# A change to a kernel

A Trainium2 kernel in raw Bass for eight cores. Each change is traced through the code before it is run; then its result is given, and at the end why.

## The inputs

From the reference program:

~~~python
kernel_name = 'mk_recurrent_d1_jaxref_1024_83c431'
def setup_inputs(seed: int = 0):
    np.random.seed(seed)
    _w = jnp.asarray
    def _L0_attn_setup():
        import jax, jax.numpy as jnp
        import numpy as np
        D_MODEL = 1024
        NHEAD = 16
        HEAD_DIM = D_MODEL // NHEAD
        WINDOW = 128
        BATCH = 2
        SEQ = 4096
        def _sliding_window_attention(q, k, v, window):
            B, H, S, D = q.shape
            W = window
            nc = S // W
            qc = q.reshape(B, H, nc, W, D)
            kb = k.reshape(B, H, nc, W, D)
            vb = v.reshape(B, H, nc, W, D)
            kprev = jnp.pad(kb, ((0, 0), (0, 0), (1, 0), (0, 0), (0, 0)))[:, :, :-1]
            vprev = jnp.pad(vb, ((0, 0), (0, 0), (1, 0), (0, 0), (0, 0)))[:, :, :-1]
            k2 = jnp.concatenate([kprev, kb], axis=3)
            v2 = jnp.concatenate([vprev, vb], axis=3)
            scores = jnp.einsum('bhcid,bhcjd->bhcij', qc, k2) / jnp.sqrt(jnp.asarray(D, dtype=q.dtype))
            i = jnp.arange(W)[:, None]
            j = jnp.arange(2 * W)[None, :]
            band = (j >= i + 1) & (j <= i + W)
            c = jnp.arange(nc)[:, None, None]
            valid = band[None] & ((c > 0) | (j[None] >= W))
            neg_inf = jnp.asarray(-jnp.inf, dtype=scores.dtype)
            scores = jnp.where(valid[None, None], scores, neg_inf)
            attn = jax.nn.softmax(scores, axis=-1)
            out = jnp.einsum('bhcij,bhcjd->bhcid', attn, v2)
            return out.reshape(B, H, S, D)
        key = jax.random.key(seed)
        kx, kq, kk, kv, ko = jax.random.split(key, 5)
        scale = 0.02
        return {'x': jax.random.normal(kx, (BATCH, SEQ, D_MODEL), dtype=jnp.float32), 'Wq': jax.random.normal(kq, (D_MODEL, D_MODEL), dtype=jnp.float32) * scale, 'Wk': jax.random.normal(kk, (D_MODEL, D_MODEL), dtype=jnp.float32) * scale, 'Wv': jax.random.normal(kv, (D_MODEL, D_MODEL), dtype=jnp.float32) * scale, 'Wo': jax.random.normal(ko, (D_MODEL, D_MODEL), dtype=jnp.float32) * scale}
    _L0_attn_in = _L0_attn_setup()
    def _L0_ffn_setup():
        import jax, jax.numpy as jnp
        import numpy as np
        INT8_MAX = 127.0
        def _absmax_scale(x, axes):
            amax = jnp.max(jnp.abs(x), axis=axes, keepdims=True)
            return jnp.maximum(amax, 1e-12) / INT8_MAX
        key = jax.random.key(seed)
        k1, k2 = jax.random.split(key)
        lhs = jax.random.normal(k1, (4, 8192, 1024), dtype=jnp.float32)
        rhs = jax.random.normal(k2, (1024, 1024), dtype=jnp.float32)
        return {'lhs': lhs, 'rhs': rhs}
    _L0_ffn_in = _L0_ffn_setup()
    _d = {
        "L0_attn_x": _L0_attn_in["x"],
        "L0_attn_Wq": _L0_attn_in["Wq"],
        "L0_attn_Wk": _L0_attn_in["Wk"],
        "L0_attn_Wv": _L0_attn_in["Wv"],
        "L0_attn_Wo": _L0_attn_in["Wo"],
        "L0_ffn_rhs": _L0_ffn_in["rhs"],
    }
    _x0 = _d["L0_attn_x"]
    _d["L0_attn_x"] = jax.random.normal(jax.random.fold_in(jax.random.key(seed), 1), (16, 2048, 1024), dtype=_x0.dtype)
    del _x0
    return _d
~~~

## The kernel

This version passes the check below. Parts that the changes do not touch are left out, as marked.

~~~python
import numpy as np
import ml_dtypes
import concourse.bass as bass
import concourse.mybir as mybir
from concourse.bass_utils import run_bass_kernel_spmd
from contextlib import ExitStack
F32 = mybir.dt.float32
BF16 = mybir.dt.bfloat16
AF = mybir.ActivationFunctionType
ALU = mybir.AluOpType
AX = mybir.AxisListType
MAGIC = 12582912.0
NC = 32
NSEQ = 16
D = 1024
VW = 16 * 65
# ... lines 17 to 23 stand in the diff
        self.named = named if named is not None else {}
        self.emit = named is not None
    def add(self, sem, n, tag):
        c = self.count.get(sem, 0) + n
# ... lines 28 to 61 stand in the diff
    x_h = dram("x", [NC * 128, D], F32)
# ... lines 63 to 75 stand in the diff
        qrhs = sb("qrhs", 8192, BF16)
        xs = [sb(f"xs{i}", 1024, F32) for i in range(XS)]
        xr = [sb(f"xr{i}", 1024, F32) for i in range(XR)]
        xnr = [sb(f"xnr{i}", 1024, BF16) for i in range(2)]
        qlr = [sb(f"qlr{i}", 1024, BF16) for i in range(2)]
        xnt = [sb(f"xnt{i}", 2048, BF16) for i in range(2)]
        qlt = [sb(f"qlt{i}", 1024, BF16) for i in range(QLR)]
        qt = [sb(f"qt{i}", 2048, BF16) for i in range(2)]
        kt = [sb(f"kt{i}", 2048, BF16) for i in range(2)]
        vv = [sb(f"vv{i}", VW, BF16) for i in range(VR)]
# ... lines 86 to 109 stand in the diff
        tok = [Tokens()]
        def op(fn, sem=None, tag=None, n=1):
            if tok[0].emit:
                i = fn()
                if sem is not None:
                    i.then_inc(S[sem], n)
            if sem is not None:
                tok[0].add(sem, n, tag)
        def need(eng, sem, tag):
            if tok[0].emit:
                eng.wait_ge(S[sem], tok[0].named[(sem, tag)])
        def landed(eng, sem, nth):
            if tok[0].emit:
                eng.wait_ge(S[sem], 16 * (nth + 1))
        def own(eng, sem):
            if tok[0].emit:
                eng.wait_ge(S[sem], tok[0].count[sem])
        def col(c, k, n=1):
            b = (c % NSM) * SMW + k
# ... lines 129 to 136 stand in the diff
            op(lambda: sync.dma_start(xs[c % XS][:], x_h[c * 128:(c + 1) * 128, :]), f"lx{c % XS}", c, 16)
        def load_xr(sync, c):
            if c >= XR:
                landed(sync, f"st{c % XR}", c // XR - 1)
            elif c < 3:
                need(sync, "v", ("rcast", 7))
# ... lines 143 to 150 stand in the diff
            need(sync, "v", ("ql", c))
            if c >= QLR:
                need(sync, "t", ("F", c - QLR, 1))
            op(lambda: sync.dma_start_transpose(view(qlt[c % QLR], 0, (128, 8), (1, 128)),
# ... lines 155 to 226 stand in the diff
            need(v, "a", ("cen", c))
            op(lambda: v.reduce_max(col(c, AMAX), xs[c % XS][:], AX.X, apply_absolute_value=True), "v")
            need(v, "p", ("rstd", c))
            own(v, "v")
            op(lambda: v.tensor_scalar(col(c, MX), col(c, AMAX), col(c, RSTD), 1e-12, ALU.mult, ALU.max), "v")
            own(v, "v")
            op(lambda: v.reciprocal(col(c, REC), col(c, MX)), "v")
            op(lambda: v.tensor_scalar_mul(col(c, LSH), col(c, MX), 0.5 / 127.0), "v", ("lsh", c))
            own(v, "v")
            op(lambda: v.tensor_scalar(col(c, SQN), col(c, REC), -127.0, col(c, RSTD), ALU.mult, ALU.mult),
# ... lines 237 to 244 stand in the diff
            e = ee[b]
            if c % NSEQ:
                a = view(e, 0, (256, 4), (1, 256))
                m = view(mask, 0, (0, 4), (1, 256))
            else:
                a = view(e, 128, (256, 4), (1, 128))
                m = view(mask, 128, (0, 4), (1, 128))
            op(lambda: v.tensor_tensor(a, a, m, ALU.mult), "v", ("mask", c, b))
        def norm(v, c, b):
            need(v, "t", ("A", c, b))
# ... lines 255 to 263 stand in the diff
            own(v, "v")
            op(lambda: v.tensor_tensor(view(ao[c % 2], b * 256, (64, 4), (1, 64)), view(p, 0, (66, 4), (1, 64)),
                                       bass.AP(sm, C_RS + 4 * (b % 2), [[192, 128], [1, 4], [0, 64]]), ALU.mult),
# ... lines 267 to 306 stand in the diff
            for i in range(VR):
                op(lambda i=i: v.memset(view(vv[i], 64, (65, 16)), 1.0), "v", ("ones", i))
            bn(v, 0)
# ... lines 310 to 368 stand in the diff
            op(lambda: a.activation(xs[c % XS][:], xs[c % XS][:], AF.Identity, scale=-1.0, bias=col(c, MEAN)),
               "a", ("cen", c))
        def qp(a, c):
            need(a, "v", ("sq", c))
# ... lines 373 to 386 stand in the diff
                need(a, "v", ("ones", c))
            op(lambda: a.copy(view(vv[c % VR], h * 8 * 65, (65, 8), (1, 64)),
                              view(pj[bank["V", c, h]], 0, (64, 8), (1, 64))), "a", ("ev", "V", c, h))
        def ex(a, c, b):
            need(a, "t", ("S", c, b))
            if c:
                need(a, "t", ("A", c - 1, b))
            if c % NSEQ:
                o, i = ee[b][:], psc[:]
            else:
                o, i = view(ee[b], 128, (256, 4), (1, 128)), view(psc, 128, (256, 4), (1, 128))
            op(lambda: a.activation(o, i, AF.Exp, scale=0.125), "a", ("exp", c, b))
        def th(a, c, h):
            need(a, "v", ("ev", "F", c, h))
# ... lines 401 to 467 stand in the diff
                        p[:, m * 256:(m + 1) * 256],
                        w[:, kc * 1024 + (2 * j + m) * 128:kc * 1024 + (2 * j + m + 1) * 128],
                        xnt[i % 2][:, kc * 256:(kc + 1) * 256],
                        start=(kc == 0 and m == 0), stop=(kc == 7), skip_group_check=True)) for m in range(2)]
            else:
                src, off, step, w = {"V": (xnt[(i // 2) % 2], (i % 2) * 128, 256, wv), "F": (qlt[i % QLR], 0, 128, qrhs),
                                     "O": (aot[i % 2], 0, 128, wo)}[k]
                for kc in range(8):
# ... lines 476 to 508 stand in the diff
                need(t, "a", ("exp", c, b - 1))
# ... lines 510 to 516 stand in the diff
            s, o = c // 2, (c % 2) * 128
            todo = []
# ... lines 519 to 531 left out
        def pe_av(t, c, b):
# ... lines 533 to 540 left out
            todo = []
            for n in range(4):
# ... lines 543 to 548 left out
                if both:
                    todo.append(lambda out=out, e0=e0, vp=vp: t.matmul(out, e[:, e0:e0 + 128], vp,
                                                                      start=True, stop=False))
                todo.append(lambda out=out, e0=e0, vc=vc, both=both: t.matmul(
# ... lines 553 to 577 stand in the diff
                need(p, "v", ("const", 0))
            nh = sm[:, C_NHALF:C_NHALF + 1]
            op(lambda: p.tensor_scalar(col(c, VE), col(c, VAR), 1e-5, 1.0, ALU.add, ALU.mult), "p")
            own(p, "p")
            op(lambda: p.tensor_tensor(col(c, Y0), col(c, VE), nh, ALU.pow), "p")
# ... lines 583 to 587 left out
            op(lambda: p.tensor_scalar(col(c, YT), col(c, YT), -0.5, 1.5, ALU.mult, ALU.add), "p")
            own(p, "p")
            op(lambda: p.tensor_tensor(col(c, RSTD), col(c, YT), col(c, Y0), ALU.mult), "p", ("rstd", c))
        def add(p, c, h):
            need(p, "v", ("ev", "O", c, h))
# ... lines 593 to 621 stand in the diff
        tok[0] = Tokens(tok[0].named)
# ... lines 623 to 639 left out
def kernel(L0_attn_x, L0_attn_Wq, L0_attn_Wk, L0_attn_Wv, L0_attn_Wo, L0_ffn_rhs):
    x = np.ascontiguousarray(np.asarray(L0_attn_x, dtype=np.float32)).reshape(8, NC * 128, D)
    tr = lambda w: np.ascontiguousarray(np.asarray(w, dtype=np.float32).T)
    bf = ml_dtypes.bfloat16
    jj = np.arange(128)[:, None]
    ii = np.arange(128)[None, :]
    shared = {
# ... lines 647 to 654 stand in the diff
    in_maps = [{"x": x[i], **shared} for i in range(8)]
    res = run_bass_kernel_spmd(_NC_CACHE[0], in_maps, core_ids=list(range(8)))
    out = np.stack([np.asarray(r["y"]) for r in res.results], axis=0)
    return out.reshape(16, 2048, 1024).astype(np.float32)
~~~

## The check

Each version is built for the chip and then run in the instruction-level simulator with its race detector on. The run must end, and the outputs must be finite and agree with the reference within bounds. A version can fail by a data race, a semaphore race, a deadlock, NaN or inf, wrong values, a read of memory that it has not written, or a refusal by the build. The simulator fills memory that was never written with NaN and refuses most reads of bytes that still belong to an earlier tile.

## Change 1, to the kernel above

~~~diff
--- before.py
+++ after.py
@@ -17,7 +17,8 @@
 XS, XR, QLR, VR, NSM = 4, 3, 6, 6, 6
 MEAN, VAR, VE, Y0, YT, RSTD, AMAX, MX, LSH, REC, SQN, BNS = 0, 1, 2, 3, 4, 5, 6, 7, 8, 9, 10, 12
 SMW = 24
-C_MAGIC, C_NMAGIC, C_NHALF, C_RST, C_RAM, C_RSC, C_RS = 144, 145, 146, 148, 156, 164, 176
+C_MAGIC, C_NHALF, C_RST, C_RAM, C_RSC, C_RS = 144, 146, 148, 156, 164, 176
+NPRE, NTL = 6, 4
 class Tokens:
     def __init__(self, named=None):
         self.count = {}
@@ -28,34 +29,55 @@
         self.count[sem] = c
         if tag is not None:
             self.named[(sem, tag)] = c
+def halves(k, *idx):
+    return [(k, i, h) for i in idx for h in range(2)]
+def slot_gaps(c):
+    s = c // 2
+    x = [("KQ"[c % 2 == 0], s + 1, g) for g in range(4)]
+    v, f, o = halves("V", c + 2), halves("F", c), halves("O", c - 1)
+    if c == 0:
+        return [[g] + halves("TR", i) for i, g in enumerate(halves("V", 4, 5))]
+    if c == 1:
+        return [halves("TR", 4, 5), halves("TR", 6, 7) + halves("F", 0)[:1], halves("F", 0, 1)[1:3], f[1:]]
+    if c == 2:
+        o0 = halves("O", 0)
+        return [x[:2], x[2:] + o0[:1], o0[1:] + o[:1], o[1:] + f]
+    if c == 3:
+        return [x[:2], x[2:], f[:1], f[1:] + o]
+    if c == NC - 2:
+        return [f[:1], f[1:], o[:1], o[1:]]
+    if c == NC - 1:
+        return [f[:1], f[1:], o[:1] + [("TA", c, 0)], o[1:] + [("TA", c, 1)]]
+    return [x[:2], x[2:] + v[:1], v[1:] + f[:1], f[1:] + o]
 def pe_order():
-    out = [("G", [("Q", 0, g) for g in range(4)])]
-    out += [("G", [("Q", 1, g)]) for g in range(4)]
-    out += [("G", [("K", 0, g) for g in range(4)])]
-    out += [("G", [("K", 1, g)]) for g in range(4)]
-    out += [("G", [("V", c, h) for c in (0, 1) for h in range(2)])]
-    out += [("G", [("V", c, h)]) for c in (2, 3) for h in range(2)]
-    out.append(("RS",))
+    one = lambda gs: [("G", [g], range(8)) for g in gs]
+    ks = lambda k, s: [(k, s, g) for g in range(4)]
+    out = one(halves("TX", 0, 1))
+    out += [("G", ks("Q", 0), range(5))] + one(halves("TX", 2)) + [("G", ks("Q", 0), range(5, 7))]
+    out += one(halves("TX", 3)) + [("G", ks("Q", 0), range(7, 8))]
+    out += one(ks("Q", 1)) + one(halves("TL", 0))
+    out += [("G", ks("K", 0), range(8))]
+    out += one(ks("K", 1)) + one(halves("TL", 1, 2))
+    out += [("G", halves("V", 0, 1), range(8))] + one(halves("TX", 4) + halves("V", 2))
+    out += one(halves("TX", 5) + halves("TL", 3) + halves("V", 3))
     for c in range(NC):
-        s = c // 2
-        x = [("G", [("KQ"[c % 2 == 0], s + 1, g)]) for g in range(4)]
-        v = [("G", [("V", c + 2, h)]) for h in range(2)]
-        f = [("G", [("F", c, h)]) for h in range(2)]
-        o = [("G", [("O", c - 1, h)]) for h in range(2)] if c else []
-        if s == 0 or s == NC // 2 - 1:
-            gaps = [o[:1], o[1:], f[:1], f[1:]]
-        else:
-            gaps = [x[:2], x[2:] + v[:1], v[1:] + f[:1], f[1:] + o]
-        for b in range(4):
+        for b, gap in enumerate(slot_gaps(c)):
             out.append(("S", c, b))
             if b:
                 out.append(("A", c, b - 1))
             elif c:
                 out.append(("A", c - 1, 3))
-            out += gaps[b]
-    out.append(("A", NC - 1, 3))
-    out += [("G", [("O", NC - 1, h)]) for h in range(2)]
+            out += one(gap)
+    last = halves("O", NC - 1)
+    out += [("A", NC - 1, 3)] + one([("TA", NC - 1, 2)])
+    out += [("G", [g], range(6)) for g in last] + one([("TA", NC - 1, 3)])
+    out += [("G", [g], range(6, 8)) for g in last]
     return out
+def evacuator(g):
+    k, i, h = g
+    if k in ("TX", "TL", "TR"):
+        return "av"[h == 0]
+    return "v" if k in "FO" else "a"
 def build():
     nc = bass.Bass("TRN2", target_bir_lowering=False)
     dram = lambda n, shp, dt, k="ExternalInput": nc.dram_tensor(n, shp, dt, kind=k).ap()
@@ -63,13 +85,18 @@
     w_hs = [dram(n, [D, D], F32) for n in ("wqt", "wkt", "wvt", "wot")]
     rhst_h = dram("rhst", [D, D], F32)
     mask_h = dram("mask", [128, 256], BF16)
-    ident_h = dram("ident", [128, 128], F32)
-    sel_h = dram("sel", [8, 1024], F32)
+    ident_h = dram("ident", [128, 128], BF16)
+    rs_h = dram("rs_scratch", [D], F32, "Internal")
     y_h = dram("y", [NC * 128, D], F32, "ExternalOutput")
     order = pe_order()
-    groups = [g for o in order if o[0] == "G" for g in o[1]]
-    bank = {g: i % 4 for i, g in enumerate(groups)}
-    before = {g: groups[i - 4] for i, g in enumerate(groups) if i >= 4}
+    groups = list(dict.fromkeys(g for o in order if o[0] == "G" for g in o[1]))
+    early = [g for g in groups if g[0] in ("TX", "TL")]
+    bank, before = {}, {}
+    for r, gs in enumerate(([g for g in groups if g not in early], early)):
+        for i, g in enumerate(gs):
+            bank[g] = 4 * r + i % 4
+            if i >= 4:
+                before[g] = gs[i - 4]
     with ExitStack() as es:
         sb = lambda n, cols, dt: es.enter_context(nc.sbuf_tensor(n, [128, cols], dt))
         wq, wk, wv, wo = [sb(n, 8192, BF16) for n in ("wq", "wk", "wv", "wo")]
@@ -86,24 +113,23 @@
         ee = [sb(f"ee{i}", 1024, BF16) for i in range(4)]
         ao = [sb(f"ao{i}", 1024, BF16) for i in range(2)]
         aot = [sb(f"aot{i}", 1024, BF16) for i in range(2)]
-        zz = [sb(f"zz{i}", 512, F32) for i in range(2)]
+        zb, tb = sb("zz", 1024, F32), sb("tt", 1024, F32)
+        zz, tt = [[t[:, h * 512:(h + 1) * 512] for h in range(2)] for t in (zb, tb)]
         gg = [sb(f"gg{i}", 1024, F32) for i in range(2)]
-        tt = [sb(f"tt{i}", 512, F32) for i in range(2)]
         rsb = sb("rsb", 1024, F32)
         mask = sb("mask_s", 256, BF16)
-        ident = sb("ident_s", 128, F32)
+        ident = sb("ident_s", 128, BF16)
         sm = sb("sm", 192, F32)
-        rsrow = es.enter_context(nc.sbuf_tensor("rsrow", [8, 128], F32))
-        sel = es.enter_context(nc.sbuf_tensor("sel_s", [8, 1024], F32))
         ps = lambda n, cols: es.enter_context(nc.psum_tensor(n, [128, cols], F32))
         pj = [ps(f"pj{i}", 512) for i in range(4)]
         psc = ps("psc", 1024)
         pav = [ps(f"pav{i}", 512) for i in range(2)]
-        names = ["t", "a", "v", "p", "lm", "li", "lsel"] + [f"trs{i}" for i in range(4)]
+        banks = [p[:] for p in pj + pav] + [psc[:, 0:512], psc[:, 512:1024]]
+        names = ["t", "a", "v", "p", "lm", "li", "rsw", "rsr", "stl"]
         names += [f"w{w}{k}" for w in "qkvo" for k in range(8)]
         names += [f"lx{i}" for i in range(XS)] + [f"lr{i}" for i in range(XR)] + [f"st{i}" for i in range(XR)]
         names += [f"{n}{i}" for n in ("txn", "tql", "tao") for i in range(2)]
-        names += [f"rh{i}" for i in range(5)]
+        names += [f"rh{i}" for i in range(7)]
         S = {n: es.enter_context(nc.semaphore("s_" + n)) for n in names}
         nc.const_aps.register(F32, MAGIC, sm[:, C_MAGIC:C_MAGIC + 1])
         block = es.enter_context(nc.Block())
@@ -129,8 +155,10 @@
             return sm[:, b:b + n]
         def view(t, off, *dims):
             return bass.AP(t, off, [[t.shape[1], 128]] + [list(d) for d in dims])
-        stage = [xr[0], xr[1], xr[2], gg[0], gg[1]]
-        rst_bf = [ao[0], ao[1], aot[0], aot[1]]
+        stage = [xr[0], xr[1], xr[2], gg[0], gg[1], zb, tb]
+        rst_bf = [aot[0], aot[1], ao[1]]
+        def emptied(eng, g):
+            need(eng, evacuator(g), ("ev",) + g)
         def load_x(sync, c):
             if c >= XS:
                 need(sync, "v", ("ql", c - XS))
@@ -143,8 +171,9 @@
             op(lambda: sync.dma_start(xr[c % XR][:], x_h[c * 128:(c + 1) * 128, :]), f"lr{c % XR}", c, 16)
         def t_xn(sync, c):
             need(sync, "v", ("xn", c))
-            if c >= 4:
-                need(sync, "t", ("V", 2 * (c // 2 - 2) + 1, 1))
+            sp = c // 2 - 2
+            need(sync, "t", ("V", 2 * sp + 1, 1))
+            need(sync, "t", ("K", sp, 3))
             o = view(xnt[(c // 2) % 2], (c % 2) * 128, (256, 8), (1, 128))
             op(lambda: sync.dma_start_transpose(o, view(xnr[c % 2], 0, (128, 8), (1, 128))), f"txn{c % 2}", c, 16)
         def t_ql(sync, c):
@@ -155,72 +184,87 @@
                                                 view(qlr[c % 2], 0, (128, 8), (1, 128))), f"tql{c % 2}", c, 16)
         def t_ao(sync, c):
             need(sync, "v", ("norm", c, 3))
-            if c >= 2:
-                need(sync, "t", ("O", c - 2, 1))
-            elif c == 0:
-                for r in range(4):
-                    landed(sync, f"trs{r}", 1)
+            need(sync, "t", ("O", c - 2, 1) if c >= 2 else ("TR", 6 + c, 1))
             op(lambda: sync.dma_start_transpose(view(aot[c % 2], 0, (128, 8), (1, 128)),
                                                 view(ao[c % 2], 0, (128, 8), (1, 128))), f"tao{c % 2}", c, 16)
         def store(sync, c):
             need(sync, "p", ("add", c, 1))
             op(lambda: sync.dma_start(y_h[c * 128:(c + 1) * 128, :], xr[c % XR][:]), f"st{c % XR}", c, 16)
+        def store_last(sync):
+            c = NC - 1
+            for h, sem in enumerate((f"st{c % XR}", "stl")):
+                need(sync, "pv"[h], ("add", c, h))
+                op(lambda h=h: sync.dma_start(y_h[c * 128:(c + 1) * 128, h * 512:(h + 1) * 512],
+                                              xr[c % XR][:, h * 512:(h + 1) * 512]), sem, c, 16)
         def load_rh(sync, i):
-            if i >= 5:
-                need(sync, "v", ("rcast", i - 5))
-            op(lambda: sync.dma_start(stage[i % 5][:], rhst_h[i * 128:(i + 1) * 128, :]), f"rh{i % 5}", i, 16)
-        def t_rh(sync, i):
-            need(sync, "v", ("rcast", i))
-            o = view(qrhs, i * 128, (1024, 8), (1, 128))
-            op(lambda: sync.dma_start_transpose(o, view(rst_bf[i % 4], 0, (128, 8), (1, 128))), f"trs{i % 4}", i, 16)
+            if i >= 7:
+                need(sync, "v", ("rcast", i - 7))
+            op(lambda: sync.dma_start(stage[i % 7][:], rhst_h[i * 128:(i + 1) * 128, :]), f"rh{i % 7}", i, 16)
+        def load_rs(sync):
+            need(sync, "v", ("rsc", 6))
+            op(lambda: sync.dma_start(bass.AP(rs_h.tensor, 0, [[1, 128], [128, 8]]), sm[:, C_RST:C_RST + 8],
+                                       allow_slow_non_contiguous=True), "rsw", 0, 16)
+            landed(sync, "rsw", 0)
+            op(lambda: sync.dma_start(rsb[:], bass.AP(rs_h.tensor, 0, [[0, 128], [1, 1024]])), "rsr", 0, 16)
         def emit_sync(sync):
-            load_x(sync, 0)
-            load_x(sync, 1)
-            op(lambda: sync.dma_start(mask[:], mask_h[:]), "lm", 0, 16)
-            load_x(sync, 2)
-            load_x(sync, 3)
-            op(lambda: sync.dma_start(ident[:], ident_h[:]), "li", 0, 16)
-            op(lambda: sync.dma_start(sel[:], sel_h[:]), "lsel", 0, 16)
-            for c in range(2):
-                t_xn(sync, c)
-            t_xn(sync, 2)
-            t_ql(sync, 0)
-            t_xn(sync, 3)
-            t_ql(sync, 1)
-            for i in range(5):
+            for c in range(6):
+                load_x(sync, c)
+            landed(sync, "wv4", 0)
+            for i in range(8):
                 load_rh(sync, i)
-            t_ql(sync, 2)
-            t_ql(sync, 3)
-            load_x(sync, 4)
-            for i in range(8):
-                t_rh(sync, i)
-                if i < 3:
-                    load_rh(sync, i + 5)
-            for c in range(NC + 1):
+            t_ql(sync, 4)
+            t_ql(sync, 5)
+            load_x(sync, 6)
+            load_rs(sync)
+            for c in range(NC):
                 if c:
                     t_ao(sync, c - 1)
-                if c + 5 < NC:
+                if 2 <= c < NC - 5:
                     load_x(sync, c + 5)
                 if c:
                     load_xr(sync, c - 1)
                 if c >= 2:
                     store(sync, c - 2)
-                if c + 4 < NC:
+                if 2 <= c < NC - 4:
                     t_xn(sync, c + 4)
                     t_ql(sync, c + 4)
-            store(sync, NC - 1)
+            load_xr(sync, NC - 1)
+            store(sync, NC - 2)
+            store_last(sync)
             for i in range(XR):
                 landed(sync, f"st{i}", (NC - 1 - i) // XR)
+            landed(sync, "stl", 0)
         def bn(v, c):
             landed(v, f"lx{c % XS}", c // XS)
             for h in range(2):
                 op(lambda h=h: v.bn_stats(col(c, BNS + 6 * h, 6), xs[c % XS][:, h * 512:(h + 1) * 512]), "v")
             own(v, "v")
             op(lambda: v.bn_aggr(col(c, MEAN, 2), col(c, BNS, 12)), "v", ("bn", c))
+        def ev_t(eng, g):
+            k, i, h = g
+            need(eng, "t", g)
+            if k == "TX":
+                if i >= 4:
+                    need(eng, "t", ("V", 2 * (i // 2 - 2) + 1, 1))
+                dst = view(xnt[(i // 2) % 2], (i % 2) * 128 + h * 1024, (256, 4), (1, 128))
+            elif k == "TL":
+                dst = view(qlt[i % QLR], h * 512, (128, 4), (1, 128))
+            elif k == "TR":
+                dst = view(qrhs, i * 128 + h * 4096, (1024, 4), (1, 128))
+            else:
+                dst = view(aot[i % 2], h * 256, (128, 2), (1, 128))
+            n = 256 if k == "TA" else 512
+            src = banks[bank[g]][:, 0:n // 2].bitcast(BF16).rearrange("p (k t) -> p k t", t=128)
+            if evacuator(g) == "v":
+                op(lambda: eng.tensor_copy(dst, src), "v", ("ev",) + g)
+            else:
+                op(lambda: eng.copy(dst, src), "a", ("ev",) + g)
         def xn(v, c):
             need(v, "p", ("rstd", c))
-            if c >= 2:
-                landed(v, f"txn{c % 2}", c // 2 - 1)
+            if 2 <= c < NPRE + 2:
+                need(v, "t", ("TX", c - 2, 1))
+            elif c >= 2:
+                landed(v, f"txn{c % 2}", (c - 2 - NPRE) // 2)
             op(lambda: v.tensor_scalar(xnr[c % 2][:], xs[c % XS][:], col(c, MEAN), col(c, RSTD),
                                        ALU.subtract, ALU.mult), "v", ("xn", c))
         def amax(v, c):
@@ -237,8 +281,10 @@
                "v", ("sq", c))
         def ql(v, c):
             need(v, "a", ("qp", c))
-            if c >= 2:
-                landed(v, f"tql{c % 2}", c // 2 - 1)
+            if 2 <= c < NTL + 2:
+                need(v, "t", ("TL", c - 2, 1))
+            elif c >= 2:
+                landed(v, f"tql{c % 2}", (c - 2 - NTL) // 2)
             op(lambda: v.tensor_scalar(qlr[c % 2][:], xs[c % XS][:], -MAGIC, None, ALU.add), "v", ("ql", c))
         def msk(v, c, b):
             need(v, "a", ("exp", c, b))
@@ -255,9 +301,8 @@
             if b == 0:
                 if c >= 2:
                     landed(v, f"tao{c % 2}", c // 2 - 1)
-                elif c == 0:
-                    for r in range(4):
-                        landed(v, f"trs{r}", 1)
+                elif c == 1:
+                    need(v, "t", ("TR", 5, 1))
             p = pav[b % 2]
             rc = sm[:, C_RS + 4 * (b % 2):C_RS + 4 * (b % 2) + 4]
             op(lambda: v.reciprocal(rc, view(p, 64, (66, 4))), "v")
@@ -267,40 +312,54 @@
                "v", ("norm", c, b))
         def zev(v, c, h):
             need(v, "t", ("F", c, h))
-            op(lambda: v.scalar_tensor_tensor(zz[h][:], pj[bank["F", c, h]][:], col(c, LSH),
+            landed(v, "rsr", 0)
+            op(lambda: v.scalar_tensor_tensor(zz[h], banks[bank["F", c, h]], col(c, LSH),
                                               rsb[:, h * 512:(h + 1) * 512], ALU.mult, ALU.mult),
                "v", ("ev", "F", c, h))
         def gate(v, c, h):
             need(v, "a", ("tanh", c, h))
             g = gg[c % 2][:, h * 512:(h + 1) * 512]
-            op(lambda: v.scalar_tensor_tensor(g, g, 1.0, zz[h][:], ALU.add, ALU.mult), "v", ("g", c, h))
+            op(lambda: v.scalar_tensor_tensor(g, g, 1.0, zz[h], ALU.add, ALU.mult), "v", ("g", c, h))
         def t1(v, c, h):
             need(v, "t", ("O", c, h))
             need(v, "v", ("g", c, h))
             if c:
                 need(v, "p", ("add", c - 1, h))
-            op(lambda: v.tensor_tensor(tt[h][:], pj[bank["O", c, h]][:], gg[c % 2][:, h * 512:(h + 1) * 512],
+            op(lambda: v.tensor_tensor(tt[h], banks[bank["O", c, h]], gg[c % 2][:, h * 512:(h + 1) * 512],
                                        ALU.mult), "v", ("ev", "O", c, h))
+        def add_last(v):
+            c = NC - 1
+            landed(v, f"lr{c % XR}", c // XR)
+            own(v, "v")
+            r = xr[c % XR][:, 512:1024]
+            op(lambda: v.tensor_tensor(r, tt[1], r, ALU.add), "v", ("add", c, 1))
         def rabs(v, i):
-            landed(v, f"rh{i % 5}", i // 5)
-            op(lambda: v.reduce_max(sm[:, C_RAM + i:C_RAM + i + 1], stage[i % 5][:], AX.X,
+            landed(v, f"rh{i % 7}", i // 7)
+            op(lambda: v.reduce_max(sm[:, C_RAM + i:C_RAM + i + 1], stage[i % 7][:], AX.X,
                                     apply_absolute_value=True), "v")
-            own(v, "v")
-            op(lambda: v.tensor_scalar(sm[:, C_RAM + i:C_RAM + i + 1], sm[:, C_RAM + i:C_RAM + i + 1], 1e-12, None,
-                                       ALU.max), "v")
-            own(v, "v")
-            op(lambda: v.reciprocal(sm[:, C_RSC + i:C_RSC + i + 1], sm[:, C_RAM + i:C_RAM + i + 1]), "v")
-            op(lambda: v.tensor_scalar_mul(sm[:, C_RST + i:C_RST + i + 1], sm[:, C_RAM + i:C_RAM + i + 1],
-                                           1.0 / 127.0), "v")
-            own(v, "v")
-            op(lambda: v.tensor_scalar_mul(sm[:, C_RSC + i:C_RSC + i + 1], sm[:, C_RSC + i:C_RSC + i + 1], 127.0),
-               "v", ("rsc", i))
+        def rscale(v, i):
+            ram, rsc, rst = [sm[:, o + i:o + i + 2] for o in (C_RAM, C_RSC, C_RST)]
+            own(v, "v")
+            op(lambda: v.tensor_scalar(ram, ram, 1e-12, None, ALU.max), "v")
+            own(v, "v")
+            op(lambda: v.reciprocal(rsc, ram), "v")
+            op(lambda: v.tensor_scalar_mul(rst, ram, 1.0 / 127.0), "v")
+            own(v, "v")
+            op(lambda: v.tensor_scalar_mul(rsc, rsc, 127.0), "v", ("rsc", i))
         def rcast(v, i):
             need(v, "a", ("rq", i))
-            if i >= 4:
-                landed(v, f"trs{i % 4}", 0)
-            op(lambda: v.tensor_scalar(rst_bf[i % 4][:], stage[i % 5][:], -MAGIC, None, ALU.add),
+            if i >= 3:
+                need(v, "t", ("TR", i - 3, 1))
+            op(lambda: v.tensor_scalar(rst_bf[i % 3][:], stage[i % 7][:], -MAGIC, None, ALU.add),
                "v", ("rcast", i))
+        def evac_v(v, g):
+            k, i, h = g
+            if k == "F":
+                zev(v, i, h)
+            elif k == "O":
+                t1(v, i, h)
+            elif evacuator(g) == "v":
+                ev_t(v, g)
         def emit_vector(v):
             op(lambda: v.memset(sm[:, C_MAGIC:C_MAGIC + 1], MAGIC), "v")
             op(lambda: v.memset(sm[:, C_NHALF:C_NHALF + 1], -0.5), "v", ("const", 0))
@@ -310,59 +369,85 @@
             bn(v, 1)
             xn(v, 0)
             xn(v, 1)
+            evac_v(v, ("TX", 0, 0))
+            evac_v(v, ("TX", 1, 0))
             bn(v, 2)
             amax(v, 0)
             xn(v, 2)
             bn(v, 3)
             amax(v, 1)
             xn(v, 3)
+            evac_v(v, ("TX", 2, 0))
+            evac_v(v, ("TX", 3, 0))
             ql(v, 0)
             amax(v, 2)
             ql(v, 1)
             amax(v, 3)
+            evac_v(v, ("TL", 0, 0))
             ql(v, 2)
+            bn(v, 4)
+            bn(v, 5)
+            xn(v, 4)
+            xn(v, 5)
+            amax(v, 4)
+            amax(v, 5)
+            evac_v(v, ("TL", 1, 0))
+            evac_v(v, ("TL", 2, 0))
             ql(v, 3)
-            for i in range(9):
-                if i < 8:
-                    rabs(v, i)
-                if i:
-                    rcast(v, i - 1)
-            need(v, "t", ("rst", 0))
-            op(lambda: v.tensor_copy(rsrow[:], pav[0][0:8, 0:128]), "v", ("rsrow", 0))
-            need(v, "t", ("rsb", 0))
-            op(lambda: v.tensor_copy(rsb[:], psc[:]), "v", ("rsb", 0))
+            ql(v, 4)
+            rabs(v, 0)
+            evac_v(v, ("TX", 4, 0))
+            rabs(v, 1)
+            rscale(v, 0)
+            evac_v(v, ("TX", 5, 0))
+            evac_v(v, ("TL", 3, 0))
+            ql(v, 5)
+            rabs(v, 2)
+            rcast(v, 0)
+            rabs(v, 3)
+            rcast(v, 1)
+            rscale(v, 2)
+            extra = {(0, 0): [(rcast, 2)], (0, 1): [(rabs, 4), (rabs, 5), (rscale, 4), (rcast, 3)],
+                     (0, 2): [(rabs, 6), (rcast, 4)], (0, 3): [(rabs, 7), (rscale, 6), (rcast, 5)],
+                     (1, 0): [(rcast, 6), (evac_v, ("TR", 4, 0)), (rcast, 7)]}
+            held, gates = None, []
             for c in range(NC):
-                ln = c + 4 < NC
-                if c >= 2:
-                    t1(v, c - 2, 1)
-                if c:
-                    norm(v, c - 1, 3)
-                msk(v, c, 0)
-                if ln:
-                    bn(v, c + 4)
-                if c:
-                    gate(v, c - 1, 1)
-                norm(v, c, 0)
-                msk(v, c, 1)
-                if ln:
-                    xn(v, c + 4)
-                    amax(v, c + 4)
-                norm(v, c, 1)
-                msk(v, c, 2)
-                if ln:
-                    ql(v, c + 4)
-                zev(v, c, 0)
-                norm(v, c, 2)
-                msk(v, c, 3)
-                gate(v, c, 0)
-                zev(v, c, 1)
-                if c:
-                    t1(v, c - 1, 0)
-            t1(v, NC - 2, 1)
+                ln = 2 <= c < NC - 4
+                for b, gap in enumerate(slot_gaps(c)):
+                    if held:
+                        evac_v(v, held)
+                        if held[0] == "F":
+                            gates.append(held[1:])
+                        held = None
+                    if b:
+                        norm(v, c, b - 1)
+                    elif c:
+                        norm(v, c - 1, 3)
+                    msk(v, c, b)
+                    if ln and b == 0:
+                        bn(v, c + 4)
+                    for g in gates:
+                        gate(v, *g)
+                    gates = []
+                    for f, i in extra.get((c, b), []):
+                        f(v, i)
+                    if ln and b == 1:
+                        xn(v, c + 4)
+                        amax(v, c + 4)
+                    if ln and b == 2:
+                        ql(v, c + 4)
+                    todo = [g for g in gap if evacuator(g) == "v" and g != ("TR", 4, 0)]
+                    if b == 3:
+                        held = todo.pop()
+                    for g in todo:
+                        evac_v(v, g)
+                        if g[0] == "F":
+                            gates.append(g[1:])
+            evac_v(v, held)
             norm(v, NC - 1, 3)
-            gate(v, NC - 1, 1)
             t1(v, NC - 1, 0)
             t1(v, NC - 1, 1)
+            add_last(v)
         def cen(a, c):
             need(a, "v", ("bn", c))
             need(a, "v", ("xn", c))
@@ -373,14 +458,14 @@
             op(lambda: a.activation(xs[c % XS][:], xs[c % XS][:], AF.Copy, scale=col(c, SQN), bias=MAGIC),
                "a", ("qp", c))
         def rq(a, i):
-            need(a, "v", ("rsc", i))
-            st = stage[i % 5]
+            need(a, "v", ("rsc", i - i % 2))
+            st = stage[i % 7]
             op(lambda: a.activation(st[:], st[:], AF.Copy, scale=sm[:, C_RSC + i:C_RSC + i + 1], bias=MAGIC),
                "a", ("rq", i))
         def ev_qk(a, k, s, g):
             need(a, "t", (k, s, g))
             dst = (qt if k == "Q" else kt)[s % 2]
-            op(lambda: a.copy(dst[:, g * 512:(g + 1) * 512], pj[bank[k, s, g]][:]), "a", ("ev", k, s, g))
+            op(lambda: a.copy(dst[:, g * 512:(g + 1) * 512], banks[bank[k, s, g]]), "a", ("ev", k, s, g))
         def ev_v(a, c, h):
             need(a, "t", ("V", c, h))
             if h == 0 and c < VR:
@@ -401,67 +486,86 @@
             if c >= 2:
                 need(a, "v", ("ev", "O", c - 2, h))
             op(lambda: a.activation(gg[c % 2][:, h * 512:(h + 1) * 512], zz[h][:], AF.Tanh), "a", ("tanh", c, h))
+        def evac_a(a, g):
+            k, i, h = g
+            if k in ("Q", "K"):
+                ev_qk(a, *g)
+            elif k == "V":
+                ev_v(a, i, h)
+            elif evacuator(g) == "a":
+                ev_t(a, g)
         def emit_scalar(a):
+            op(lambda: a.dma_start(ident[:], ident_h[:]), "li", 0, 16)
+            op(lambda: a.dma_start(mask[:], mask_h[:]), "lm", 0, 16)
             op(lambda: a.preload_act_table(AF.Exp))
             need(a, "v", ("const", 0))
+            evac_a(a, ("TX", 0, 1))
             cen(a, 0)
+            evac_a(a, ("TX", 1, 1))
             cen(a, 1)
             qp(a, 0)
             cen(a, 2)
+            evac_a(a, ("TX", 2, 1))
             qp(a, 1)
             cen(a, 3)
+            evac_a(a, ("TX", 3, 1))
             for g in range(4):
                 ev_qk(a, "Q", 0, g)
             qp(a, 2)
             qp(a, 3)
             for g in range(4):
                 ev_qk(a, "Q", 1, g)
-            rq(a, 0)
+            evac_a(a, ("TL", 0, 1))
+            cen(a, 4)
+            cen(a, 5)
             for g in range(4):
                 ev_qk(a, "K", 0, g)
-            rq(a, 1)
-            rq(a, 2)
+            qp(a, 4)
+            qp(a, 5)
             for g in range(4):
                 ev_qk(a, "K", 1, g)
-                if g % 2:
-                    rq(a, 3 + g // 2)
-            for c in range(2):
-                for h in range(2):
-                    ev_v(a, c, h)
-            for c in range(2, 4):
-                for h in range(2):
-                    ev_v(a, c, h)
-                    if (c, h) != (3, 1):
-                        rq(a, 5 + (c - 2) * 2 + h)
+            for i in (1, 2):
+                evac_a(a, ("TL", i, 1))
+            for g in halves("V", 0, 1):
+                evac_a(a, g)
+            for g in [("TX", 4, 1)] + halves("V", 2) + [("TX", 5, 1), ("TL", 3, 1)]:
+                evac_a(a, g)
+            rq(a, 0)
+            rq(a, 1)
+            evac_a(a, ("V", 3, 0))
+            rq(a, 2)
+            evac_a(a, ("V", 3, 1))
+            rq(a, 3)
+            extra = {(0, 1): [4, 5], (0, 3): [6, 7]}
+            tanhs = []
             for c in range(NC):
-                s = c // 2
-                mid = 0 < s < NC // 2 - 1
-                k = "KQ"[c % 2 == 0]
-                ex(a, c, 0)
-                if c:
-                    th(a, c - 1, 1)
-                if mid:
-                    ev_qk(a, k, s + 1, 0)
-                    ev_qk(a, k, s + 1, 1)
-                ex(a, c, 1)
-                if c + 4 < NC:
-                    cen(a, c + 4)
-                if mid:
-                    ev_qk(a, k, s + 1, 2)
-                    ev_qk(a, k, s + 1, 3)
-                    ev_v(a, c + 2, 0)
-                ex(a, c, 2)
-                if c + 4 < NC:
-                    qp(a, c + 4)
-                if mid:
-                    ev_v(a, c + 2, 1)
-                ex(a, c, 3)
-                th(a, c, 0)
-            th(a, NC - 1, 1)
+                ln = 2 <= c < NC - 4
+                for b, gap in enumerate(slot_gaps(c)):
+                    ex(a, c, b)
+                    for g in tanhs:
+                        th(a, *g)
+                    if ln and b == 1:
+                        cen(a, c + 4)
+                    if ln and b == 2:
+                        qp(a, c + 4)
+                    for i in extra.get((c, b), []):
+                        rq(a, i)
+                    for g in gap:
+                        evac_a(a, g)
+                    tanhs = [g[1:] for g in gap if g[0] == "F"]
+            for b in (2, 3):
+                evac_a(a, ("TA", NC - 1, b))
         def group_steps(t, g):
             k, i, j = g
-            p = pj[bank[g]]
-            if k in "QK":
+            p = banks[bank[g]]
+            if k[0] == "T":
+                src = {"TX": xnr, "TL": qlr, "TA": ao}.get(k)
+                src, n = (src[i % 2], 4 if k != "TA" else 2) if src else (rst_bf[i % 3], 4)
+                o = p[:, 0:n * 64].bitcast(BF16)
+                yield [(lambda m=m: t.transpose(o[:, m * 128:(m + 1) * 128],
+                                                src[:, (j * n + m) * 128:(j * n + m + 1) * 128], ident[:]))
+                       for m in range(n)]
+            elif k in "QK":
                 w = wq if k == "Q" else wk
                 for kc in range(8):
                     yield [(lambda kc=kc, m=m: t.matmul(
@@ -476,33 +580,59 @@
                     yield [lambda kc=kc: t.matmul(p[:], src[:, off + kc * step:off + kc * step + 128],
                                                   w[:, kc * 1024 + j * 512:kc * 1024 + (j + 1) * 512],
                                                   start=(kc == 0), stop=(kc == 7))]
-        def pe_groups(t, gs):
+        def pe_ready(t, g):
+            k, i, j = g
+            if g in before:
+                emptied(t, before[g])
+            if k == "TX" and j == 0:
+                if i == 0:
+                    landed(t, "li", 0)
+                need(t, "v", ("xn", i))
+            if k == "TL" and j == 0:
+                need(t, "v", ("ql", i))
+            if k == "TR" and j == 0:
+                need(t, "v", ("rcast", i))
+            if k == "TA":
+                need(t, "v", ("norm", i, j))
+            chunks = [2 * i, 2 * i + 1] if k in "QK" else [i] if k == "V" else []
+            for c in chunks if j == 0 else []:
+                if c < NPRE:
+                    for h in range(2):
+                        emptied(t, ("TX", c, h))
+                else:
+                    landed(t, f"txn{c % 2}", (c - NPRE) // 2)
+            if k == "F":
+                if j == 0 and i >= NTL:
+                    landed(t, f"tql{i % 2}", (i - NTL) // 2)
+                for h in range(2):
+                    if j == 0 and i < NTL:
+                        emptied(t, ("TL", i, h))
+                    if i == 0:
+                        emptied(t, ("TR", 4 * j + 3, h))
+            if k == "O" and j == 0:
+                if i == NC - 1:
+                    emptied(t, ("TA", i, 2))
+                else:
+                    landed(t, f"tao{i % 2}", i // 2)
+                if i == 0:
+                    for kc in range(8):
+                        landed(t, f"wo{kc}", 0)
+        def pe_groups(t, gs, ks):
             for g in gs:
-                k, i, j = g
-                if g in before:
-                    b = before[g]
-                    need(t, "v" if b[0] in "FO" else "a", ("ev",) + b)
-                if k in "QK" and j == 0:
-                    for c in (2 * i, 2 * i + 1):
-                        landed(t, f"txn{c % 2}", c // 2)
-                if k == "F" and j == 0:
-                    landed(t, f"tql{i % 2}", i // 2)
-                    if i == 0:
-                        for r in range(4):
-                            landed(t, f"trs{r}", 1)
-                if k == "O" and j == 0:
-                    landed(t, f"tao{i % 2}", i // 2)
-                    if i == 0:
-                        for kc in range(8):
-                            landed(t, f"wo{kc}", 0)
+                if ks[0] == 0:
+                    pe_ready(t, g)
+                elif g == ("O", NC - 1, 0):
+                    emptied(t, ("TA", NC - 1, 3))
             steps = [list(group_steps(t, g)) for g in gs]
             first = gs[0] in (("Q", 0, 0), ("K", 0, 0), ("V", 0, 0))
-            for kc in range(8):
+            for kc in ks:
                 if first:
                     landed(t, f"w{gs[0][0].lower()}{kc}", 0)
                 for g, st in zip(gs, steps):
+                    if kc >= len(st):
+                        continue
                     for n, f in enumerate(st[kc]):
-                        last = kc == 7 and n == len(st[kc]) - 1
+                        last = kc == len(st) - 1 and n == len(st[kc]) - 1
                         op(f, "t" if last else None, g)
         def pe_scores(t, c, b):
             if b:
@@ -510,7 +640,8 @@
             elif c:
                 need(t, "a", ("exp", c - 1, 3))
             else:
-                need(t, "v", ("rsb", 0))
+                for g in early[-4:]:
+                    emptied(t, g)
             if b == 0 and c % 2 == 0:
                 for k in "QK":
                     need(t, "a", ("ev", k, c // 2, 3))
@@ -553,25 +684,14 @@
                     out, e[:, e0 + 128:e0 + 256], vc, start=not both, stop=True))
             for n, f in enumerate(todo):
                 op(f, "t" if n == len(todo) - 1 else None, ("A", c, b))
-        def pe_rs(t):
-            need(t, "v", ("rsc", 7))
-            landed(t, "li", 0)
-            landed(t, "lsel", 0)
-            op(lambda: t.transpose(pav[0][0:8, 0:128], sm[:, C_RST:C_RST + 8], ident[:]), "t", ("rst", 0))
-            need(t, "v", ("rsrow", 0))
-            for i in range(8):
-                op(lambda i=i: t.matmul(psc[:, i * 128:(i + 1) * 128], sel[:, i * 128:(i + 1) * 128], rsrow[:],
-                                        start=True, stop=True), "t" if i == 7 else None, ("rsb", 0))
         def emit_tensor(t):
             for o in order:
                 if o[0] == "G":
-                    pe_groups(t, o[1])
+                    pe_groups(t, o[1], o[2])
                 elif o[0] == "S":
                     pe_scores(t, o[1], o[2])
-                elif o[0] == "A":
+                else:
                     pe_av(t, o[1], o[2])
-                else:
-                    pe_rs(t)
         def rstd(p, c):
             need(p, "v", ("bn", c))
             if c == 0:
@@ -593,29 +713,39 @@
             if h == 0:
                 landed(p, f"lr{c % XR}", c // XR)
             r = xr[c % XR][:, h * 512:(h + 1) * 512]
-            op(lambda: p.tensor_tensor(r, tt[h][:], r, ALU.add), "p", ("add", c, h))
+            op(lambda: p.tensor_tensor(r, tt[h], r, ALU.add), "p", ("add", c, h))
         def load_w(p, w):
             t, src = (wq, wk, wv, wo)[w], w_hs[w]
             for kc in range(8):
                 op(lambda kc=kc: p.dma_start(t[:, kc * 1024:(kc + 1) * 1024], src[kc * 128:(kc + 1) * 128, :]),
                    f"w{'qkvo'[w]}{kc}", 0, 16)
         def emit_gpsimd(p):
-            load_w(p, 0)
-            rstd(p, 0)
-            rstd(p, 1)
-            load_w(p, 1)
-            rstd(p, 2)
-            rstd(p, 3)
-            load_w(p, 2)
+            for w in range(3):
+                load_w(p, w)
+                rstd(p, 2 * w)
+                rstd(p, 2 * w + 1)
+            landed(p, "rh4", 0)
             load_w(p, 3)
-            for c in range(NC + 1):
-                if c >= 2:
-                    add(p, c - 2, 1)
-                if c + 4 < NC:
-                    rstd(p, c + 4)
-                if 1 <= c:
-                    add(p, c - 1, 0)
-            add(p, NC - 1, 1)
+            held = None
+            for c in range(2, NC):
+                for b, gap in enumerate(slot_gaps(c)):
+                    todo = [held] if held else []
+                    held = None
+                    for g in gap:
+                        if g[0] == "O":
+                            todo.append(g)
+                    if b == 3 and gap[-1] == todo[-1]:
+                        held = todo.pop()
+                    if b == 0 and c < NC - 4:
+                        for g in todo:
+                            add(p, *g[1:])
+                        rstd(p, c + 4)
+                        todo = []
+                    for g in todo:
+                        add(p, *g[1:])
+            if held:
+                add(p, *held[1:])
+            add(p, NC - 1, 0)
         programs = [emit_sync, emit_vector, emit_scalar, emit_tensor, emit_gpsimd]
         for f in programs:
             f(None)
@@ -647,8 +777,7 @@
         "wqt": tr(L0_attn_Wq), "wkt": tr(L0_attn_Wk), "wvt": tr(L0_attn_Wv), "wot": tr(L0_attn_Wo),
         "rhst": tr(L0_ffn_rhs),
         "mask": np.concatenate([jj > ii, jj <= ii], axis=1).astype(bf),
-        "ident": np.eye(128, dtype=np.float32),
-        "sel": np.repeat(np.eye(8, dtype=np.float32), 128, axis=1),
+        "ident": np.eye(128).astype(bf),
     }
     if _NC_CACHE[0] is None:
         _NC_CACHE[0] = build()
~~~

### Trace

1. The diff, in order.
- Constants: `C_NMAGIC` goes; `NPRE=6` and `NTL=4` arrive.
- `slot_gaps`, `pe_order`, `evacuator`: a new PE order with groups TX, TL, TR and TA (PE transposes).
- DRAM: `ident` becomes bf16, `sel` goes, `rs_scratch` arrives. Early groups use banks 4..7 (`pav`, `psc` halves), all others banks 0..3.
- SBUF: `zz` and `tt` are halves of `zb` and `tb`; both also become stages 5 and 6. `rst_bf` is `aot[0]`, `aot[1]`, `ao[1]`.
- Sync: new waits in `t_xn` and `t_ao`, `store_last`, `load_rs`; the mask and ident loads leave this queue.
- Vector and scalar: `ev_t`, `rscale`, `add_last`, held evacuations, slot loops; the scalar queue loads ident, then mask.
- PE: `pe_ready`, split `ks` ranges; `pe_rs` goes. Pool: `add` follows the gaps.

2. Do the gaps cover each group once? c=0 gives V4, V5, TR0..3. c=1 gives TR4..7, F0, F1. c=2 gives Q2, O0, O1, F2. c=3 gives K2, F3, O2. c=4 gives Q3, V6, F4, O3. c=30 gives F30, O29; c=31 gives F31, O30, TA0, TA1; the tail gives TA2, TA3, O31. No group is missing or doubled.

3. Can `held = todo.pop()` meet an empty list? At b=3: c=0 holds TR(3,0), c=1 F(1,1), c=2 F(2,1), c=31 O(30,1). Pool reads `todo[-1]` at b=3 from c=2 on: O(1,1), O(2,1), and O(30,1) at the end. Never empty.

4. Early banks: the 20 early groups rotate over four banks, each after the first four waiting on `emptied(t, before[g])`. TX(4,0) waits for TL(1,0), which vector evacuates earlier. `S(0,0)` waits for `early[-4:]`, TX5 and TL3, which occupy all four banks. `psc` and `pav` are clean for attention.

5. A transpose writes `p[:, 0:256].bitcast(BF16)`, 512 dense elements, four blocks of even length on 4-byte starts. The Trainium skill says a 2-byte transpose lands correctly there. TA uses 128 fp32 words and evacuates the same 256 elements.

6. Is `rst_bf` reused too early? `rcast(3)` at (0,1) waits for TR(0,1), in PE gap (0,0). `rcast(7)` waits for TR(4,1), after vector has evacuated TR(4,0). TR(5,0) needs bank owner TR(3,0), the held evacuation done at the start of (1,0). `norm(1,0)` waits for TR(5,1) before writing `ao[1]`; `t_ao(0)` and `t_ao(1)` wait for TR6 and TR7. No cycle.

7. Does F(0,0) read all of its `qrhs`? TR(i) writes columns i*128 in each 1024 block. F(0,0) reads columns 0..511 and waits for both halves of TR3; F(0,1) waits for TR7. Each evacuating engine takes TR in order, so the earlier ones are included.

8. Rings. `ql(4)` and `ql(5)` wait for TL(2,1) and TL(3,1); `ql(6)` waits for tql0 at 16, from chunk 4. `xn(8)` waits for txn0 at 16, from chunk 6. `t_xn(8)` waits for V(5,1) and K(2,3); K2 now follows V5, and the added line is present.

9. `zb` and `tb` as stages: `zev(0,0)` runs at (1,1), after `rcast(5)` on vector at (0,3); `t1(0,0)` runs at c=2, after `rcast(6)`. `rsb` is guarded by `landed(v, "rsr", 0)`, and the DRAM bounce by `landed(sync, "rsw", 0)`. The scatter address p + 128*i matches the row order.

10. The tail: `O31` steps 0..5 read `aot[1]` columns 0..767, from TA0..TA2; `emptied(t, ("TA", i, 2))` covers them. Steps 6 and 7 wait for TA3. TA2, O(31,0), O(31,1), TA3 sit in four different banks. `st1` counts 11 stores, ending at 176, and `landed` asks for (31-1)//3+1 = 11. This closes.

11. The two moved loads: `op(lambda: a.dma_start(ident[:], ident_h[:]), "li", 0, 16)`, then the mask with "lm". Ident is read first by TX(0,0), behind `landed(t, "li", 0)`. Who waits for "lm"? `msk` is printed whole: `need(v, "a", ("exp", c, b))`, then the multiply reading `mask`. `emit_vector`, `bn`, `norm` and `ex` contain no "lm" wait either.

12. Was it covered before? The old sync queue issued the mask load between `load_x(1)` and `load_x(2)`, and `bn(2)`, `bn(3)` waited for the later lx2 and lx3. A checker that takes one queue as ordered would find the mask landed by then. By the Trainium skill, such DMAs are not complete in issue order, so this cover was thin. After the change the mask is the last DMA on the scalar queue, and "li" belongs to an earlier one. No printed later completion stands in for it.

13. Does `need(v, "a", ("exp", 0, 0))` cover it? Exp follows the DMA's issue on the scalar engine, but the DMA's data lands independently; with no later DMA on that queue, only its own semaphore at 16 proves landing. Parts of `pe_scores` and `pe_av` are left out. A wait inside `pe_scores` would reach `msk` through exp; none is printed.

14. Weighing: order, banks, rings, stages and tail close. The standing fault is the mask write against vector's first `msk(v, 0, 0)`, unordered by any printed line. In time the small load should land long before, so values would be right and a race detector would be what objects. The forecast is a data race on `mask`, with real doubt because of the lines left out.

Verdict before the run: it fails with a data race (chance of passing: 45 in 100).

### Result

The version failed with a data race.

~~~text
RaceCondition: Single-core race (core 0)
READ(mask_s) without proper synchronization with prior op WRITE(mask_s) that updates s_lm to 16, but this READ only waited on s_lm >= 0. The prior op is SDMA packets on HWDGE queue of Activation (qActDynamicHW) engines 0,1,2,3,4,5,6,7,8,9,10,11,12,13,14,15 (#1 on engine 0).
Prior Instruction I-2693 : ACT DMACopy out=[dt.bfloat16@mask_s_set:[[256, 128], [1, 256]]] in=[dt.bfloat16@mask_set:[[256, 128], [1, 256]]] queue=qActDynamicHW mode=Copy oob_is_err=True cce_op=AluOpType.bypass single_packet=False ant_dge_precooked=True  update:S[s_lm]+=16
Current Instruction I-714 : DVE TensorTensor out=[dt.bfloat16@ee0_set+128:[[1024, 128], [256, 4], [1, 128]]] in=[dt.bfloat16@ee0_set+128:[[1024, 128], [256, 4], [1, 128]], dt.bfloat16@mask_s_set+128:[[256, 128], [0, 4], [1, 128]]] op=AluOpType.mult  update:S[s_v]++1
~~~

## Trying a fix

Steps 11 to 14 found this fault. I-2693, the Activation-queue load of `mask_s`, raises `s_lm` to 16. I-714, the DVE multiply on `ee0` in `msk(v, 0, 0)`, waited only for `s_lm >= 0`. Vector needs `landed(v, "lm", 0)`, that is 16, before its first mask read.

~~~diff
--- before.py
+++ after.py
@@ -288,4 +288,6 @@
             op(lambda: v.tensor_scalar(qlr[c % 2][:], xs[c % XS][:], -MAGIC, None, ALU.add), "v", ("ql", c))
         def msk(v, c, b):
+            if c == 0 and b == 0:
+                landed(v, "lm", 0)
             need(v, "a", ("exp", c, b))
             e = ee[b]
~~~

The wait asks for 16 on `lm`, exactly what the one mask load adds. The load stands before `preload_act_table` on the scalar queue and waits for nothing from vector, so no cycle arises. Later `msk` calls follow the wait on vector. No tag count or space changes. The `li`, weight, `rh`, `rsw` and `rsr` loads have printed waits. The main risk is a second race that the first one hid, in the many reused buffers. Chance of passing: 81 in 100.

The patched version failed with a data race.

~~~text
RaceCondition: Single-core race (core 0)
WRITE(zz) without proper synchronization with prior op READ(zz) which is DVE instruction #139, but this WRITE is only synchronized with DVE instructions through #136.
Prior Instruction I-812 : DVE TensorScalarPtr out=[dt.float32@gg0_set:[[1024, 128], [1, 512]]] in=[dt.float32@gg0_set:[[1024, 128], [1, 512]], 1, dt.float32@zz_set:[[1024, 128], [1, 512]]] op0=AluOpType.add reverse0=False op1=AluOpType.mult reverse1=False apply_transpose=False is_tensor_scalar_addr=False is_scalar_tensor_tensor=True is_tensor_tensor_scan=False negate_second_output=False  update:S[s_v]++1
[cut]
~~~

### A second try, on top of the first

The `mask_s` race is gone; a fault that it hid now shows. DVE #139, I-812, reads `zz` and writes the first half of `gg0`, so it is `gate(v, 0, 0)`. The message is cut before the current instruction. By the slot loop, that is likely `zev(v, 1, 0)`. Change 1 places `norm(1,1)`, `msk(1,2)`, `gate(0,0)`, `zev(0,1)`, `zev(1,0)` in slot (1,2). The reciprocal of `norm` is #136, which its `own` waits for; multiply, mask and gate are #137 to #139. The PE wait for F brings no later DVE count, so the rewrite of `zz[0]` is ordered only through #136. `zev(1,1)` has the same gap behind `gate(0,1)`. A repair must order each `zev` after the gate of the preceding chunk and same half. One wait in `zev` covers every slot.

~~~diff
--- before.py
+++ after.py
@@ -316,4 +316,6 @@
             need(v, "t", ("F", c, h))
             landed(v, "rsr", 0)
+            if c:
+                need(v, "v", ("g", c - 1, h))
             op(lambda: v.scalar_tensor_tensor(zz[h], banks[bank["F", c, h]], col(c, LSH),
                                               rsb[:, h * 512:(h + 1) * 512], ALU.mult, ALU.mult),
~~~

`gate(c-1, h)` always precedes `zev(c, h)` on vector: in slot (1,2) for chunk 1, half 0, in (1,3) before the held F(1,1), and in (30,0) before F(30,0). The wait therefore names a count from earlier DVE work and cannot deadlock. `gate` already waits for tanh, so scalar's read is covered. No counts or space change. `tt`, `gg` and the reciprocals have waits between reuse; a further hidden race is the remaining risk. Chance of passing: 80 in 100.

The patched version passed the check.

The passing run confirms both waits together; the second hunk was never run without the first, and the patched version was not run on a chip. The patch gives both reads and rewrites the order that they lacked. For `mask_s` this is an order that a chip needs. For `zz` the read and the rewrite are both on the vector engine, in that order in its queue, and no run here shows that a chip would have met that fault. It gives up starting `zev(1,0)` before `gate(0,0)` is done, and `zev(1,1)` before `gate(0,1)`; where `norm`'s `own` already stands between, the wait is redundant. The second forecast's "in (30,0) before F(30,0)" names the wrong gate: `gate(29,0)` runs in (29,3); (30,0) holds `gate(29,1)`. No further place shows.

## Why change 1 failed

The rule is in the message and in the Trainium skill's DMA page: data has landed only at the full increment of 16. Exp stands after the DMA's issue, which says nothing about landing.

The earlier kernel had no `lm` wait either. There the load sat on the sync queue ahead of `load_x(2)` and `load_x(3)`, whose semaphores `bn` waited on. By the same page, a semaphore increment lands after every earlier write of its DMA engine, and these 128-partition loads use all 16 engines; likely the checker counted this too. On a chip the order is missing after the change, though a small load issued at the start would likely land long before; not run.

The second rule: between two compute instructions of the vector engine, a rewrite needs the completion of the earlier read, and for this checker program order on that engine is not enough. Apart from `zev(1,0)` after `gate(0,0)` and `zev(1,1)` after `gate(0,1)`, a `norm`, with its `own`, stands between a gate and the next `zev` of that half.

The trace in hindsight. The forecast was right, and by the real cause: steps 11 and 12 found the unwaited `lm` and what had covered it before. Step 12 calls that cover thin, but the later loads use all 16 engines.

The trace missed the second fault. Step 9 argues the reuse of `zb` from program order alone, for the stages, and never compares one chunk's `zev` with the preceding gate. For stage 5 the `own` in `norm(0,3)` supplies the order. For stage 6 it is the `own` in `norm(1,0)`, since `rcast(6)` follows `norm(0,3)`. Between `gate(0,0)` and `zev(1,0)`, and between `gate(0,1)` and `zev(1,1)`, nothing did. Step 14 is therefore too broad where it says that order and stages close.

Step 13 rested on left-out parts of `pe_scores` and `pe_av`; the message's `s_lm >= 0` settles that no wait there helped.

To carry over. When a DMA is moved to another issuing queue, list every wait on its own semaphore; if there is none, find which later completion on the old queue stood in for it and whether the new queue has one before the first read. When work is reordered on the vector engine, check also that each rewrite of a buffer still has a wait that proves its last read complete, or an explicit drain after that read.
